# A change to a kernel

A Trainium2 kernel in raw Bass. Each change is traced through the code before it is run; then its result is given, and at the end why.

## The inputs

From the reference program:

~~~python
kernel_name = 'mk_dlrm_tower_d1_rec_r8_6d6032'
~~~

The reference program's inputs, by name, type and shape:

~~~text
dense_ctx: float32 [1024, 16]
ids: int32 [1024, 39]
tbl_0: float32 [12500, 16]
tbl_1: float32 [12500, 16]
tbl_2: float32 [125000, 16]
tbl_3: float32 [125000, 16]
tbl_4: float32 [12500, 16]
tbl_5: float32 [1000, 16]
tbl_6: float32 [12500, 16]
tbl_7: float32 [1000, 16]
tbl_8: float32 [125000, 16]
tbl_9: float32 [1000, 16]
tbl_10: float32 [125000, 16]
tbl_11: float32 [12500, 16]
tbl_12: float32 [12500, 16]
tbl_13: float32 [12500, 16]
tbl_14: float32 [125000, 16]
tbl_15: float32 [1250, 16]
tbl_16: float32 [125000, 16]
tbl_17: float32 [1000, 16]
tbl_18: float32 [1250, 16]
tbl_19: float32 [12500, 16]
tbl_20: float32 [125000, 16]
tbl_21: float32 [1250, 16]
tbl_22: float32 [1250, 16]
tbl_23: float32 [125000, 16]
tbl_24: float32 [125000, 16]
tbl_25: float32 [125000, 16]
tbl_26: float32 [1250, 16]
tbl_27: float32 [125000, 16]
tbl_28: float32 [1000, 16]
tbl_29: float32 [1250, 16]
tbl_30: float32 [1250, 16]
tbl_31: float32 [12500, 16]
tbl_32: float32 [125000, 16]
tbl_33: float32 [1250, 16]
tbl_34: float32 [1250, 16]
tbl_35: float32 [12500, 16]
tbl_36: float32 [1250, 16]
tbl_37: float32 [125000, 16]
tbl_38: float32 [1000, 16]
W_top1: float32 [272, 512]
b_top1: float32 [512]
W_top2: float32 [512, 256]
b_top2: float32 [256]
W_top3: float32 [256, 1]
L0_rec_W0: float32 [128, 1521, 1]
L0_rec_W1: float32 [128, 4992, 1]
~~~

## The kernel

This version passes the check below. Lines that stand in the diff are not repeated here, as marked.

~~~python
from contextlib import ExitStack
# ... lines 2 to 15 stand in the diff
    D = tables[0].shape[1]
    H = w0.shape[0]
    ND = dense.shape[1]
    M1, M2 = w_top2.shape
    TILES = NB // P
# ... lines 21 to 43 stand in the diff
        def bank(name):
            return ctx.enter_context(nc.psum_tensor(name, [P, 512], F32))
# ... lines 46 to 64 stand in the diff
        wt2 = sb("wt2", [P, M1 // P, M2])
        wt3 = sb("wt3", [P, M2 // P])
        bt1 = sb("bt1", [P, M1 // P])
        bt2 = sb("bt2", [P, M2 // P])
# ... lines 69 to 81 stand in the diff
        g_sb = sb("g_sb", [H, GF, P])
        z2 = sb("z2", [H, P])
# ... lines 84 to 93 stand in the diff
        s_w0 = sem("w0_loaded")
        s_w1 = sem("w1_loaded")
        s_dense = sem("dense_loaded")
# ... lines 97 to 113 stand in the diff
        s_htc = sem("h1_t_ready")
        s_xt = sem("x_transposed")
        s_xd = sem("xd_ready")
        s_g = sem("g_done")
        s_gc = sem("g_ready")
        s_l2 = sem("layer2_done")
        s_z2 = sem("z2_ready")
        s_m1 = sem("mlp1_done")
        s_m1c = sem("m1_ready")
        s_m2 = sem("mlp2_done")
        s_m2c = sem("m2_ready")
# ... lines 125 to 151 stand in the diff
            with nc.allow_non_contiguous_dma(reason="biases and the last layer, 1024 numbers, one per partition"):
# ... lines 153 to 183 stand in the diff
                                            bass.IndirectOffsetOnAxis(ap=idx[par][:, f:f + 1], axis=0)
                                            ).then_inc(s_gather[par], 16)
# ... lines 186 to 200 stand in the diff
            dve.tensor_single_scalar(mask[:, 1:2], odd_bit[:, :], D, op=ALU.is_equal).then_inc(s_mask, 1)
            dve.wait_ge(s_mask, 3)
# ... lines 203 to 356 stand in the diff
            pe.wait_ge(s_const, 2)
# ... lines 358 to 371 stand in the diff
                    elif kind == "dense":
                        m = pe.transpose(dst[0:ND, :], dense_in[:, a + i, :], ident[:, :])
# ... lines 374 to 521 stand in the diff
def kernel(**inputs):
    import numpy as _np
    import concourse.bacc as _bacc
    from concourse import mybir as _mybir
    from concourse.bass_utils import run_bass_kernel_spmd as _run
    nc = _bacc.Bacc("TRN2", target_bir_lowering=False, num_devices=1)
    arrays, a = {}, {}
    for name in _INS:
        x = _np.ascontiguousarray(inputs[name])
        arrays[f"in_{name}"] = x
        a[name] = nc.dram_tensor(f"in_{name}", x.shape, _mybir.dt.from_np(x.dtype), kind="ExternalInput").ap()
    n = inputs["ids"].shape[0]
    out = nc.dram_tensor("out_y", (n, 1), _mybir.dt.float32, kind="ExternalOutput").ap()
    build(nc, a["dense_ctx"], a["ids"], [a[t] for t in TABLES], a["W_top1"], a["b_top1"], a["W_top2"], a["b_top2"],
          a["W_top3"], a["L0_rec_W0"], a["L0_rec_W1"], out)
    r = _run(nc, [arrays], core_ids=[0])
    return r.results[0]["out_y"]
~~~

## The check

Each version is built for the chip and then run in the instruction-level simulator with its race detector on. The run must end, and the outputs must be finite and agree with the reference within bounds. A version can fail by a data race, a semaphore race, a deadlock, NaN or inf, wrong values, a read of memory that it has not written, or a refusal by the build. The simulator fills memory that was never written with NaN and refuses most reads of bytes that still belong to an earlier tile.

## Change 1, to the kernel above

~~~diff
--- before.py
+++ after.py
@@ -2,14 +2,16 @@
 import concourse.bass as bass
 from concourse import mybir
 F32 = mybir.dt.float32
-BF16 = mybir.dt.bfloat16
+F32R = mybir.dt.float32r
 I32 = mybir.dt.int32
 ALU = mybir.AluOpType
 ACT = mybir.ActivationFunctionType
 P = 128
-PARTS = 3
 SHIFTS = 3
-RING = 4
+LAG = 2
+PROD_RING = 3
+PART_RING = 2
+SLOTS = 4
 BATCHES = (6, 5, 5)
 def build(nc, dense, ids, tables, w_top1, b_top1, w_top2, b_top2, w_top3, w0, w1, out):
     NB, NF = ids.shape
@@ -21,23 +23,35 @@
     KR = SHIFTS * NF
     NSHIFT = NF // 2 + 1
     CHUNKS = -(-NSHIFT // SHIFTS)
-    rows = [min(SHIFTS, NSHIFT - SHIFTS * j) * NF for j in range(CHUNKS)]
+    shifts = [min(SHIFTS, NSHIFT - SHIFTS * j) for j in range(CHUNKS)]
+    rows = [n * NF for n in shifts]
     COL = 512
     SB = COL // D
     BLOCKS = P // SB
+    HALF = 2 * COL
+    NP = 2 * CHUNKS
     GROUPS = P // 8
     GF = NF + 1
-    PT = BLOCKS * CHUNKS
-    assert NF % 2 == 1 and D == 16 and H == P and TILES % 2 == 0 and PT % RING == 0
-    items = [("A", 0)]
-    for c in range(BLOCKS):
-        for j in range(CHUNKS):
-            items.append(("B", c, j))
-            if j == 2 and c + 1 < BLOCKS:
-                items.append(("A", c + 1))
-    NI = len(items)
-    assert NI % 2 == 0
-    item_at = {it: n for n, it in enumerate(items)}
+    assert NF % 2 == 1 and D == 16 and H == P and TILES % 2 == 0 and TILES >= 6
+    steps = [("m1", 0), ("XT", 0), ("XT", 1), ("L1", 0), ("L1", 1)]
+    steps += [("HT", k) for k in range(4)] + [("L1", 2), ("L1", 3), ("m2", 0), ("L1", 4), ("L1", 5), ("m3", 0)]
+    steps += [("G", i) for i in range(4)] + [("L1", 6), ("L1", 7)] + [("G", i) for i in range(4, 8)]
+    steps += [("L1", 8), ("L1", 9)] + [("G", i) for i in range(8, 12)] + [("L1", 10), ("L1", 11)]
+    steps += [("T", k) for k in range(4)] + [("L2", 0), ("L1", 12), ("L1", 13)]
+    TILE_OF = {"T": 1, "XT": 0, "L1": 0, "HT": -1, "G": -1, "L2": -1, "m1": -2, "m2": -2, "m3": -2}
+    PER = {"T": 4, "XT": 2, "HT": 4, "G": 12, "L2": 1, "m1": 1, "m2": 1}
+    jobs = [s for s in steps if s[0] not in ("L1", "m3")]
+    bank_of = {job: n % 4 for n, job in enumerate(jobs)}
+    tail_steps = [("m1", -1)] + [("HT", k) for k in range(4)] + [("m2", -1)]
+    tail_steps += [("G", i) for i in range(4)] + [("m3", -1)] + [("G", i) for i in range(4, 12)]
+    tail_steps += [("L2", 0), ("m1", 0), ("m2", 0), ("m3", 0)]
+    tail_bank, turn = {}, 0
+    for name, i in tail_steps:
+        tail_bank[name, i] = tail_bank["m2", i] if name == "m3" else turn % 4
+        turn += name != "m3"
+    def present(name, has1, has2, more):
+        off = TILE_OF[name]
+        return more if off == 1 else off == 0 or (has1 if off == -1 else has2)
     with ExitStack() as ctx:
         def sb(name, shape, dt=F32):
             return ctx.enter_context(nc.sbuf_tensor(name, shape, dt))
@@ -46,19 +60,14 @@
         def sem(name):
             return ctx.enter_context(nc.semaphore(name))
         ident = sb("ident", [P, P])
-        ident_bf = sb("ident_bf", [P, P], BF16)
-        wrap = sb("wrap", [KR, 2 * NF], BF16)
-        select = sb("select", [KR, CHUNKS, SHIFTS, NF], BF16)
-        replicate = sb("replicate", [KR, SHIFTS, NF], BF16)
+        begun = sb("begun", [1, 1])
         part_no = sb("part_no", [P, 1], I32)
         odd_bit = sb("odd_bit", [P, 1], I32)
         mask = sb("mask", [P, 2])
-        w0_raw = sb("w0_raw", [H, NF, NF])
-        w0_cols = sb("w0_cols", [H, NF, 2 * NF])
         w0_rows = sb("w0_rows", [H, 2 * NF, NF])
         w0_pairs = sb("w0_pairs", [H, NSHIFT, NF])
-        w0_t = sb("w0_t", [KR, CHUNKS, H])
-        w1_raw = sb("w1_raw", [H, NF, H])
+        w0_hi = sb("w0_hi", [KR, CHUNKS, H], F32R)
+        w0_lo = sb("w0_lo", [KR, CHUNKS, H], F32R)
         w1_t = sb("w1_t", [P, NF, H])
         wt1 = sb("wt1", [P, 2, M1])
         wt1_dense = sb("wt1_dense", [ND, M1])
@@ -69,13 +78,12 @@
         dense_in = sb("dense_in", [P, TILES, ND])
         dense_t = sb("dense_t", [ND, NB])
         idx = [sb(f"idx{p}", [P, NF], I32) for p in range(2)]
-        emb = [sb(f"emb{p}", [P, NF, D]) for p in range(2)]
-        begun = sb("begun", [1, 1])
-        rest = sb("rest", [P, D, NF])
-        split = sb("split", [P, D, PARTS, NF], BF16)
-        x3 = sb("x3", [KR, P, D], BF16)
-        xa = sb("xa", [KR, P, D])
-        prod = sb("prod", [KR, RING, COL])
+        emb = [sb(f"emb{p}", [P, KR, D]) for p in range(2)]
+        xa = [sb(f"xa{p}", [KR, P, D]) for p in range(2)]
+        shifted = sb("shifted", [P, SLOTS, P * D])
+        prod = sb("prod", [KR, PROD_RING, HALF])
+        p_hi = sb("p_hi", [KR, PART_RING, HALF], F32R)
+        p_lo = sb("p_lo", [KR, PART_RING, HALF], F32R)
         h1 = sb("h1", [H, P, D])
         h1_t = sb("h1_t", [P, GROUPS, H])
         xd = sb("xd", [P, GROUPS, 2, GF])
@@ -84,10 +92,11 @@
         m1 = sb("m1", [P, M1 // P, P])
         m2 = sb("m2", [P, M2 // P, P])
         y = sb("y", [1, NB])
-        b_ex = [bank(f"b_ex{i}") for i in range(2)]
-        b_h = bank("b_h")
-        b_m = bank("b_m")
-        b_g = [bank(f"b_g{i}") for i in range(4)]
+        raw = shifted[:, :, :].rearrange("p s n -> p (s n)")
+        w1_raw = raw[0:H, 0:NF * H].rearrange("h (f q) -> h f q", f=NF)
+        w0_cols = raw[0:H, NF * H:NF * H + 2 * NF * NF].rearrange("h (f q) -> h f q", f=NF)
+        b_h = [bank(f"b_h{i}") for i in range(BLOCKS)]
+        b_r = [bank(f"b_r{i}") for i in range(4)]
         s_ids = [sem(f"ids_loaded{p}") for p in range(2)]
         s_gather = [sem(f"gathered{p}") for p in range(2)]
         s_begun = sem("gather_begun")
@@ -97,17 +106,18 @@
         s_mlpw = sem("mlp_weights_loaded")
         s_zero = sem("pool_zeroed")
         s_const = sem("pool_consts")
-        s_sel = sem("select_ready")
         s_mask = sem("mask_ready")
         s_w0v = sem("w0_pairs_step")
         s_prep = sem("prep_transposed")
         s_prepped = sem("prep_copied")
-        s_split = sem("split_step")
-        s_t3 = sem("parts_transposed")
-        s_x3 = sem("x3_ready")
-        s_ex = sem("expanded")
+        s_w0lo = sem("w0_lo_ready")
+        s_emb3 = sem("emb_tripled")
+        s_t = sem("emb_transposed")
         s_xa = sem("xa_ready")
+        s_shift = [sem(f"shifted{k}") for k in range(SLOTS)]
         s_prod = sem("product_ready")
+        s_hi = sem("hi_ready")
+        s_lo = sem("lo_ready")
         s_l1 = sem("product_used")
         s_h1 = sem("h1_ready")
         s_ht = sem("h1_transposed")
@@ -125,27 +135,32 @@
         s_m3 = sem("mlp3_done")
         s_y = sem("y_ready")
         s_out = sem("out_stored")
+        copied = {"T": s_xa, "XT": s_xd, "HT": s_htc, "G": s_gc, "L2": s_z2, "m1": s_m1c, "m2": s_y}
         block = ctx.enter_context(nc.Block())
         prep = [("w0", 0, 4), ("w0", 4, CHUNKS - 5), ("w0", CHUNKS - 1, 1), ("dense", 0, 4), ("dense", 4, 4)]
         prep += [("w1", f, min(4, NF - f)) for f in range(0, NF, 4)]
+        W0_PREPS = 3
         def over_tiles(eng, tile, last):
-            tile(0, 0, False, False)
-            tile(1, 1, True, False)
-            with eng.Fori(1, TILES // 2) as u:
-                tile(2 * u, 0, True, True)
-                tile(2 * u + 1, 1, True, True)
+            tile(0, 0, False, False, True)
+            tile(1, 1, True, False, True)
+            with eng.Fori(1, TILES // 2 - 1) as u:
+                tile(2 * u, 0, True, True, True)
+                tile(2 * u + 1, 1, True, True, True)
+            tile(TILES - 2, 0, True, True, True)
+            tile(TILES - 1, 1, True, True, False)
             last()
+        def slot_uses(j):
+            same = [i for i in range(CHUNKS) if i % SLOTS == j % SLOTS]
+            return sum(shifts[i] for i in same), sum(shifts[i] for i in same if i <= j)
         @block.sync
         def _(sp):
-            def load_ids(t, par, has1, has2):
-                if has2:
-                    sp.wait_ge(s_gather[par], (t - par) * (8 * NF))
+            def load_ids(t, par):
                 sp.dma_start(idx[par][:, :], ids[bass.ds(t * P, P), :]).then_inc(s_ids[par], 16)
-            load_ids(0, 0, False, False)
-            sp.dma_start(w0_raw[:, :, :], w0.rearrange("h (f q) o -> h f (q o)", f=NF)).then_inc(s_w0, 16)
-            load_ids(1, 1, True, False)
+            load_ids(0, 0)
+            sp.dma_start(w0_rows[:, 0:NF, :], w0.rearrange("h (f q) o -> h f (q o)", f=NF)).then_inc(s_w0, 16)
+            load_ids(1, 1)
             sp.dma_start(dense_in[:, :, :], dense.rearrange("(t p) n -> p t n", p=P)).then_inc(s_dense, 16)
-            sp.dma_start(w1_raw[:, :, :], w1.rearrange("h (f q) o -> h f (q o)", f=NF)).then_inc(s_w1, 16)
+            sp.dma_start(w1_raw, w1.rearrange("h (f q) o -> h f (q o)", f=NF)).then_inc(s_w1, 16)
             sp.dma_start(wt1[:, :, :], w_top1[0:2 * P, :].rearrange("(k p) n -> p k n", p=P)).then_inc(s_mlpw, 16)
             sp.dma_start(wt1_dense[:, :], w_top1[2 * P:2 * P + ND, :]).then_inc(s_mlpw, 16)
             sp.dma_start(wt2[:, :, :], w_top2.rearrange("(k p) n -> p k n", p=P)).then_inc(s_mlpw, 16)
@@ -153,31 +168,37 @@
                 sp.dma_start(bt1[:, :], b_top1.rearrange("(k p) -> p k", p=P)).then_inc(s_mlpw, 16)
                 sp.dma_start(bt2[:, :], b_top2.rearrange("(k p) -> p k", p=P)).then_inc(s_mlpw, 16)
                 sp.dma_start(wt3[:, :], w_top3.rearrange("(k p) n -> p (k n)", p=P)).then_inc(s_mlpw, 16)
-            with sp.Fori(1, TILES // 2) as u:
-                load_ids(2 * u, 0, True, True)
-                load_ids(2 * u + 1, 1, True, True)
+            def tile(t, par, has1, has2, more):
+                sp.wait_ge(s_xa, 4 * t + 4)
+                if more and not (isinstance(t, int) and t >= TILES - 2):
+                    sp.wait_ge(s_gather[par], (t - par) * (8 * NF) + 16 * NF)
+                    load_ids(t + 2, par)
+                for j in range(CHUNKS):
+                    if has1 or j >= SLOTS:
+                        last = 2 * (j - SLOTS) + 2 if j >= SLOTS else 2 * (j + (CHUNKS - 1 - j) // SLOTS * SLOTS) + 2 - NP
+                        sp.wait_ge(s_prod, NP * t + last)
+                    for s in range(shifts[j]):
+                        k = SHIFTS * j + s
+                        sp.dma_start(shifted[NF * s:NF * (s + 1), j % SLOTS, :],
+                                     xa[par][k:k + NF, :, :].rearrange("f b d -> f (b d)")).then_inc(s_shift[j % SLOTS], 16)
+            over_tiles(sp, tile, lambda: None)
             sp.wait_ge(s_y, TILES)
             sp.dma_start(out.rearrange("n o -> o n"), y[:, :]).then_inc(s_out, 16)
             sp.wait_ge(s_out, 16)
         @block.gpsimd
         def _(pool):
             pool.memset(ident[:, :], 0.0).then_inc(s_zero, 1)
-            pool.memset(wrap[:, :], 0.0).then_inc(s_zero, 1)
             pool.iota(part_no[:, :], pattern=[[0, 1]], base=0, channel_multiplier=1).then_inc(s_const, 1)
-            pool.wait_ge(s_zero, 2)
+            pool.wait_ge(s_zero, 1)
             pool.affine_select(out=ident[:, :], in_=ident[:, :], compare_op=ALU.not_equal, fill=1.0, base=0,
                                pattern=[[-1, P]], channel_multiplier=1).then_inc(s_const, 1)
-            for n, m in enumerate((-1, 0, 1, 2)):
-                if n:
-                    pool.wait_ge(s_const, n + 2)
-                pool.affine_select(out=wrap[:, :], in_=wrap[:, :], compare_op=ALU.not_equal, fill=1.0,
-                                   base=-NF * m, pattern=[[-1, 2 * NF]], channel_multiplier=1).then_inc(s_const, 1)
-            def gather(t, par, has1, has2):
+            pool.wait_ge(s_const, 2)
+            def gather(t, par, has1, has2, more):
                 if has2:
-                    pool.wait_ge(s_split, 4 * t - 4)
-                pool.wait_ge(s_ids[par], (t - par) * 8 + 16)
+                    pool.wait_ge(s_t, 4 * t - 4)
                 if has1:
                     pool.wait_ge(s_begun, t)
+                pool.wait_ge(s_ids[par], (t - par) * 8 + 16)
                 pool.tensor_tensor(begun[:, :], ident[0:1, 0:1], ident[0:1, 0:1], ALU.add).then_inc(s_begun, 1)
                 for f in range(NF):
                     pool.indirect_dma_start(emb[par][:, f, :], None, tables[f],
@@ -186,15 +207,7 @@
             over_tiles(pool, gather, lambda: None)
         @block.vector
         def _(dve):
-            dve.wait_ge(s_const, 6)
-            dve.tensor_copy(ident_bf[:, :], ident[:, :]).then_inc(s_sel, 1)
-            for j in range(CHUNKS):
-                for s in range(SHIFTS):
-                    k = SHIFTS * j + s
-                    if k <= NF:
-                        dve.tensor_copy(select[:, j, s, :], wrap[:, k:k + NF]).then_inc(s_sel, 1)
-            for s in range(SHIFTS):
-                dve.tensor_copy(replicate[:, s, :], wrap[:, 0:NF]).then_inc(s_sel, 1)
+            dve.wait_ge(s_const, 1)
             dve.tensor_single_scalar(odd_bit[:, :], part_no[:, :], D, op=ALU.bitwise_and).then_inc(s_mask, 1)
             dve.wait_ge(s_mask, 1)
             dve.tensor_single_scalar(mask[:, 0:1], odd_bit[:, :], 0, op=ALU.is_equal).then_inc(s_mask, 1)
@@ -203,154 +216,161 @@
             for c in range(2):
                 dve.tensor_copy(xd[:, :, c, NF], mask[:, c:c + 1].broadcast_to([P, GROUPS])).then_inc(s_mask, 1)
             dve.wait_ge(s_w0, 16)
-            dve.tensor_copy(w0_cols[:, :, 0:NF], w0_raw[:, :, :]).then_inc(s_w0v, 1)
-            dve.tensor_copy(w0_cols[:, :, NF:2 * NF], w0_raw[:, :, :]).then_inc(s_w0v, 1)
-            dve.tensor_copy(w0_rows[:, 0:NF, :], w0_raw[:, :, :]).then_inc(s_w0v, 1)
-            dve.tensor_copy(w0_rows[:, NF:2 * NF, :], w0_raw[:, :, :]).then_inc(s_w0v, 1)
-            dve.wait_ge(s_w0v, 4)
-            fc = w0_cols[:, :, :].rearrange("h f q -> h (f q)")
+            dve.tensor_copy(w0_cols[:, :, 0:NF], w0_rows[:, 0:NF, :]).then_inc(s_w0v, 1)
+            dve.tensor_copy(w0_cols[:, :, NF:2 * NF], w0_rows[:, 0:NF, :]).then_inc(s_w0v, 1)
+            dve.tensor_copy(w0_rows[:, NF:2 * NF, :], w0_rows[:, 0:NF, :]).then_inc(s_w0v, 1)
+            dve.wait_ge(s_w0v, 3)
+            fc = w0_cols.rearrange("h f q -> h (f q)")
             fr = w0_rows[:, :, :].rearrange("h f q -> h (f q)")
             dve.tensor_copy(w0_pairs[:, 0, :], fc[:, 0:(2 * NF + 1) * (NF - 1) + 1:2 * NF + 1]).then_inc(s_w0v, 1)
             for k in range(1, NSHIFT):
                 a = fc[:, k:k + (2 * NF + 1) * (NF - 1) + 1:2 * NF + 1]
                 b = fr[:, NF * k:NF * k + (NF + 1) * (NF - 1) + 1:NF + 1]
                 dve.tensor_tensor(w0_pairs[:, k, :], a, b, ALU.add).then_inc(s_w0v, 1)
-            def split_parts(t, par, has1):
-                x = emb[par][:, :, :].rearrange("p f d -> p d f")
-                dve.wait_ge(s_gather[par], (t - par) * (8 * NF) + 16 * NF)
-                if has1:
-                    dve.wait_ge(s_t3, 2 * t)
-                dve.tensor_copy(split[:, :, 0, :], x).then_inc(s_split, 1)
-                dve.wait_ge(s_split, 4 * t + 1)
-                dve.tensor_tensor(rest[:, :, :], x, split[:, :, 0, :], ALU.subtract).then_inc(s_split, 1)
-                dve.wait_ge(s_split, 4 * t + 2)
-                dve.tensor_copy(split[:, :, 1, :], rest[:, :, :]).then_inc(s_split, 1)
-                dve.wait_ge(s_split, 4 * t + 3)
-                dve.tensor_tensor(split[:, :, 2, :], rest[:, :, :], split[:, :, 1, :], ALU.subtract).then_inc(s_split, 1)
-            def mlp2_out(t):
-                dve.wait_ge(s_m2, t + 1)
-                for k in range(M2 // P):
-                    i = dve.tensor_scalar(m2[:, k, :], b_m[:, k * P:(k + 1) * P], bt2[:, k:k + 1], 0.0, ALU.add, ALU.max)
-                i.then_inc(s_m2c, 1)
-            def mlp3_out(t):
-                dve.wait_ge(s_m3, t + 1)
-                dve.tensor_copy(y[:, bass.ds(t * P, P)], b_m[0:1, 0:P]).then_inc(s_y, 1)
-            def products(t, c, has1):
-                for j in range(CHUNKS):
-                    n, it = c * CHUNKS + j, item_at[("B", c, j)]
+            for i in range(W0_PREPS):
+                _, a, n = prep[i]
+                dve.wait_ge(s_prepped, i + 1)
+                dve.tensor_tensor(w0_lo[0:rows[a], a:a + n, :], b_r[i][0:rows[a], 0:n * P].rearrange("p (j h) -> p j h", h=P),
+                                  w0_hi[0:rows[a], a:a + n, :].bitcast(F32), ALU.subtract).then_inc(s_w0lo, 1)
+            def multiply(t, par, n, has1):
+                j, half = n // 2, n % 2
+                if half == 0:
                     if j == 0:
-                        dve.wait_ge(s_xa, BLOCKS * t + c + 1)
-                    dve.wait_ge(s_ex, NI * t + it + 1)
-                    if has1 or n >= RING:
-                        dve.wait_ge(s_l1, PT * t + n - RING + 1)
-                    K = rows[j]
-                    dve.tensor_tensor(prod[0:K, n % RING, :], xa[0:K, c * SB:(c + 1) * SB, :].rearrange("k b d -> k (b d)"),
-                                      b_ex[it % 2][0:K, :], ALU.mult).then_inc(s_prod, 1)
-            def spread_x(t, has1):
-                for k in range(2):
-                    dve.wait_ge(s_xt, 2 * t + k + 1)
-                    src = b_g[2 + k][:, 0:8 * NF].rearrange("p (g f) -> p g f", f=NF)
-                    for c in range(2):
-                        i = dve.tensor_scalar(xd[:, 8 * k:8 * k + 8, c, 0:NF], src, mask[:, c:c + 1], None, ALU.mult)
-                    i.then_inc(s_xd, 1)
-            def tile(t, par, has1, has2, more=True):
-                products(t, 0, has1)
-                if has2:
-                    mlp2_out(t - 2)
-                products(t, 1, has1)
-                if has2:
-                    mlp3_out(t - 2)
-                products(t, 2, has1)
-                products(t, 3, has1)
-                if more:
-                    split_parts(t + 1, 1 - par, True)
-                spread_x(t, has1)
-            split_parts(0, 0, False)
-            tile(0, 0, False, False)
-            tile(1, 1, True, False)
-            with dve.Fori(1, TILES // 2 - 1) as u:
-                tile(2 * u, 0, True, True)
-                tile(2 * u + 1, 1, True, True)
-            tile(TILES - 2, 0, True, True)
-            tile(TILES - 1, 1, True, True, more=False)
-            for t in (TILES - 2, TILES - 1):
-                mlp2_out(t)
-                mlp3_out(t)
+                        dve.wait_ge(s_xa, 4 * t + 4)
+                    total, upto = slot_uses(j)
+                    dve.wait_ge(s_shift[j % SLOTS], 16 * total * t + 16 * upto)
+                last = n - PROD_RING if n >= PROD_RING else n + (NP - 1 - n) // PROD_RING * PROD_RING - NP
+                if has1 or last >= 0:
+                    dve.wait_ge(s_lo, NP * t + last + 1)
+                K, cols = rows[j], slice(half * HALF, (half + 1) * HALF)
+                dve.tensor_tensor(prod[0:K, n % PROD_RING, :], xa[par][0:K, :, :].rearrange("k b d -> k (b d)")[:, cols],
+                                  shifted[0:K, j % SLOTS, cols], ALU.mult).then_inc(s_prod, 1)
+            def lo_part(t, n, has1):
+                dve.wait_ge(s_hi, NP * t + n + 1)
+                if has1 or n >= PART_RING:
+                    dve.wait_ge(s_l1, NP * t + n - PART_RING + 1)
+                K = rows[n // 2]
+                dve.tensor_tensor(p_lo[0:K, n % PART_RING, :], prod[0:K, n % PROD_RING, :],
+                                  p_hi[0:K, n % PART_RING, :].bitcast(F32), ALU.subtract).then_inc(s_lo, 1)
+            def tile(t, par, has1, has2, more):
+                for n in range(NP + LAG):
+                    if n < NP:
+                        multiply(t, par, n, has1)
+                    if n >= LAG:
+                        lo_part(t, n - LAG, has1)
+            over_tiles(dve, tile, lambda: None)
         @block.scalar
         def _(act):
             for k, (kind, a, n) in enumerate(prep):
                 act.wait_ge(s_prep, k + 1)
+                src = b_r[k % 4][:, 0:n * P]
                 if kind == "w0":
-                    act.activation(w0_t[0:rows[a], a:a + n, :], b_g[k % 4][0:rows[a], 0:n * P].rearrange("p (j h) -> p j h", h=P),
+                    act.activation(w0_hi[0:rows[a], a:a + n, :], src[0:rows[a], :].rearrange("p (j h) -> p j h", h=P),
                                    ACT.Copy).then_inc(s_prepped, 1)
                 elif kind == "dense":
-                    act.activation(dense_t[:, a * P:(a + n) * P], b_g[k % 4][0:ND, 0:n * P], ACT.Copy).then_inc(s_prepped, 1)
+                    act.activation(dense_t[:, a * P:(a + n) * P], src[0:ND, :], ACT.Copy).then_inc(s_prepped, 1)
                 else:
-                    act.activation(w1_t[:, a:a + n, :], b_g[k % 4][:, 0:n * P].rearrange("p (j h) -> p j h", h=P),
+                    act.activation(w1_t[:, a:a + n, :], src.rearrange("p (j h) -> p j h", h=P),
                                    ACT.Copy).then_inc(s_prepped, 1)
             act.wait_ge(s_mlpw, 96)
-            def copy_x3(t, has1):
-                for k in range(2):
-                    act.wait_ge(s_t3, 2 * t + k + 1)
-                    act.activation(x3[:, :, 8 * k:8 * k + 8].rearrange("p b d -> p d b"), b_g[k][0:KR, :].bitcast(BF16).rearrange("p (d b) -> p d b", b=P),
-                                   ACT.Copy).then_inc(s_x3, 1)
-            def copy_xa(t, c, has1):
-                act.wait_ge(s_ex, NI * t + item_at[("A", c)] + 1)
-                if has1:
-                    act.wait_ge(s_prod, PT * t)
-                act.activation(xa[:, c * SB:(c + 1) * SB, :], b_ex[item_at[("A", c)] % 2][0:KR, :].rearrange("p (b d) -> p b d", d=D),
-                               ACT.Copy).then_inc(s_xa, 1)
-            def copy_h1(t, c):
-                act.wait_ge(s_l1, PT * t + CHUNKS * (c + 1))
-                act.activation(h1[:, c * SB:(c + 1) * SB, :], b_h[:, :].rearrange("p (b d) -> p b d", d=D),
-                               ACT.Copy).then_inc(s_h1, 1)
-            def copy_h1_t(t, k):
+            act.wait_ge(s_mask, 3)
+            def triple(t, par):
+                act.wait_ge(s_gather[par], (t - par) * (8 * NF) + 16 * NF)
+                act.activation(emb[par][:, NF:KR, :].rearrange("p (s f) d -> p s (f d)", s=SHIFTS - 1),
+                               emb[par][:, 0:NF, :].rearrange("p f d -> p (f d)").unsqueeze(1).broadcast_to([P, SHIFTS - 1, NF * D]),
+                               ACT.Copy).then_inc(s_emb3, 1)
+            def copy_xa(t, par, k, has):
+                act.wait_ge(s_t, 4 * t + k + 1)
+                if has and k == 0:
+                    act.wait_ge(s_prod, NP * (t - 1))
+                src = b_r[bank_of["T", k]][0:KR, :].rearrange("p (d b) -> p d b", b=P)
+                act.activation(xa[par][:, :, 4 * k:4 * k + 4].rearrange("p b d -> p d b"), src, ACT.Copy).then_inc(s_xa, 1)
+            def hi_part(t, n, has1):
+                act.wait_ge(s_prod, NP * t + n + 1)
+                if has1 or n >= PART_RING:
+                    act.wait_ge(s_l1, NP * t + n - PART_RING + 1)
+                K = rows[n // 2]
+                act.activation(p_hi[0:K, n % PART_RING, :], prod[0:K, n % PROD_RING, :], ACT.Copy).then_inc(s_hi, 1)
+            def copy_h1(t):
+                for c in range(BLOCKS):
+                    act.wait_ge(s_l1, NP * t + NP - 1 + c // 2)
+                    act.activation(h1[:, c * SB:(c + 1) * SB, :], b_h[c][:, :].rearrange("p (b d) -> p b d", d=D),
+                                   ACT.Copy).then_inc(s_h1, 1)
+            def copy_h1_t(t, k, b):
                 act.wait_ge(s_ht, 4 * t + k + 1)
-                act.activation(h1_t[:, 4 * k:4 * k + 4, :], b_g[(2 + k) % 4][:, :].rearrange("p (g h) -> p g h", h=H),
+                act.activation(h1_t[:, 4 * k:4 * k + 4, :], b_r[b][:, :].rearrange("p (g h) -> p g h", h=H),
                                ACT.Copy).then_inc(s_htc, 1)
-            def copy_g(t, b):
-                g0, n = sum(BATCHES[:b]), BATCHES[b]
-                act.wait_ge(s_g, 3 * t + b + 1)
-                for s in range(4):
-                    dst = g_sb[:, :, :].rearrange("q f (g s c) -> q g s c f", s=4, c=2)[:, g0:g0 + n, s]
-                    src = b_g[s][:, 0:n * 2 * GF].rearrange("q (g c f) -> q g c f", c=2, f=GF)
-                    act.activation(dst, src, ACT.Copy).then_inc(s_gc, 1)
-            def mlp1_out(t):
+            def spread_x(t, k, b):
+                act.wait_ge(s_xt, 2 * t + k + 1)
+                src = b_r[b][:, 0:8 * NF].rearrange("p (g f) -> p g f", f=NF)
+                for c in range(2):
+                    i = act.activation(xd[:, 8 * k:8 * k + 8, c, 0:NF], src, ACT.Copy, scale=mask[:, c:c + 1])
+                i.then_inc(s_xd, 1)
+            def copy_g(t, i, b):
+                batch, s = divmod(i, 4)
+                g0, n = sum(BATCHES[:batch]), BATCHES[batch]
+                act.wait_ge(s_g, 12 * t + i + 1)
+                dst = g_sb[:, :, :].rearrange("q f (g s c) -> q g s c f", s=4, c=2)[:, g0:g0 + n, s]
+                src = b_r[b][:, 0:n * 2 * GF].rearrange("q (g c f) -> q g c f", c=2, f=GF)
+                act.activation(dst, src, ACT.Copy).then_inc(s_gc, 1)
+            def mlp1_out(t, b):
                 act.wait_ge(s_m1, t + 1)
                 for k in range(M1 // P):
-                    i = act.activation(m1[:, k, :], b_m[:, k * P:(k + 1) * P], ACT.Relu, bias=bt1[:, k:k + 1])
+                    i = act.activation(m1[:, k, :], b_r[b][:, k * P:(k + 1) * P], ACT.Relu, bias=bt1[:, k:k + 1])
                 i.then_inc(s_m1c, 1)
-            def copy_z2(t):
+            def mlp2_out(t, b):
+                act.wait_ge(s_m2, t + 1)
+                for k in range(M2 // P):
+                    i = act.activation(m2[:, k, :], b_r[b][:, k * P:(k + 1) * P], ACT.Relu, bias=bt2[:, k:k + 1])
+                i.then_inc(s_m2c, 1)
+            def mlp3_out(t, b):
+                act.wait_ge(s_m3, t + 1)
+                act.activation(y[:, bass.ds(t * P, P)], b_r[b][0:1, 0:P], ACT.Copy).then_inc(s_y, 1)
+            def copy_z2(t, b):
                 act.wait_ge(s_l2, t + 1)
-                act.activation(z2[:, :], b_m[:, 0:P], ACT.Copy).then_inc(s_z2, 1)
-            def tile(t, par, has1, has2):
-                copy_x3(t, has1)
-                if has2:
-                    mlp1_out(t - 2)
-                if has1:
-                    copy_h1_t(t - 1, 0)
-                    copy_h1_t(t - 1, 1)
-                copy_xa(t, 0, has1)
-                if has1:
-                    copy_h1_t(t - 1, 2)
-                    copy_h1_t(t - 1, 3)
-                for c in range(BLOCKS - 1):
-                    copy_xa(t, c + 1, has1)
-                    copy_h1(t, c)
-                    if has1:
-                        copy_g(t - 1, c)
-                if has1:
-                    copy_z2(t - 1)
-                copy_h1(t, BLOCKS - 1)
+                act.activation(z2[:, :], b_r[b][:, 0:P], ACT.Copy).then_inc(s_z2, 1)
+            def copy_out(name, i, t, par, b, has):
+                if name == "T":
+                    copy_xa(t, par, i, has)
+                elif name == "XT":
+                    spread_x(t, i, b)
+                elif name == "HT":
+                    copy_h1_t(t, i, b)
+                elif name == "G":
+                    copy_g(t, i, b)
+                elif name == "L2":
+                    copy_z2(t, b)
+                elif name == "m1":
+                    mlp1_out(t, b)
+                elif name == "m2":
+                    mlp2_out(t, b)
+                else:
+                    mlp3_out(t, b)
+            def tile(t, par, has1, has2, more):
+                done = -1
+                parts = 0
+                for name, i in steps:
+                    if name == "L1":
+                        done = i
+                        continue
+                    while parts < min(done + 1 + PART_RING, NP):
+                        hi_part(t, parts, has1)
+                        parts += 1
+                    if not present(name, has1, has2, more):
+                        continue
+                    if name == "T" and i == 0:
+                        triple(t + 1, 1 - par)
+                    b = bank_of["m2" if name == "m3" else name, i]
+                    copy_out(name, i, t + TILE_OF[name], par ^ (TILE_OF[name] & 1), b, has1)
+                assert parts == NP
+                copy_h1(t)
             def tail():
-                t = TILES - 1
-                mlp1_out(t - 1)
-                for k in range(4):
-                    copy_h1_t(t, k)
-                for b in range(3):
-                    copy_g(t, b)
-                copy_z2(t)
-                mlp1_out(t)
+                for name, i in tail_steps:
+                    t = TILES - 1 + (i if name[0] == "m" else 0)
+                    copy_out(name, i, t, 1, tail_bank[name, i], True)
+            triple(0, 0)
+            for k in range(4):
+                copy_xa(0, 0, k, False)
             over_tiles(act, tile, tail)
         @block.tensor
         def _(pe):
@@ -358,14 +378,16 @@
             for k, (kind, a, n) in enumerate(prep):
                 if k >= 4:
                     pe.wait_ge(s_prepped, k - 3)
+                    if k - 4 < W0_PREPS:
+                        pe.wait_ge(s_w0lo, k - 3)
                 if kind == "w0":
-                    pe.wait_ge(s_w0v, 4 + NSHIFT)
+                    pe.wait_ge(s_w0v, 3 + NSHIFT)
                 if kind == "dense":
                     pe.wait_ge(s_dense, 16)
                 if kind == "w1":
                     pe.wait_ge(s_w1, 16)
                 for i in range(n):
-                    dst = b_g[k % 4][:, i * P:(i + 1) * P]
+                    dst = b_r[k % 4][:, i * P:(i + 1) * P]
                     if kind == "w0":
                         r = rows[a + i]
                         m = pe.transpose(dst[0:r, :], w0_pairs[:, :, :].rearrange("h k f -> h (k f)")[:, (a + i) * KR:(a + i) * KR + r], ident[:, :])
@@ -374,148 +396,126 @@
                     else:
                         m = pe.transpose(dst, w1_raw[:, a + i, :], ident[:, :])
                 m.then_inc(s_prep, 1)
-            pe.wait_ge(s_sel, 1 + CHUNKS * SHIFTS + SHIFTS)
             pe.wait_ge(s_prepped, len(prep))
             pe.wait_ge(s_mlpw, 96)
             pe.wait_ge(s_mask, 5)
-            def transpose_parts(t, has1, has2):
-                pe.wait_ge(s_split, 4 * t + 4)
-                if has2:
-                    pe.wait_ge(s_gc, 12 * (t - 1))
-                elif has1:
-                    pass
-                for k in range(2):
-                    for i in range(8):
-                        dst = b_g[k][0:KR, :].bitcast(BF16)[:, i * P:(i + 1) * P]
-                        m = pe.transpose(dst, split[:, 8 * k + i, :, :].rearrange("p a f -> p (a f)"), ident_bf[:, :])
-                    m.then_inc(s_t3, 1)
-            def transpose_h1(t, k):
+            def transpose_emb(t, par, k, b):
+                if k == 0:
+                    pe.wait_ge(s_emb3, t + 1)
+                for i in range(4):
+                    m = pe.transpose(b_r[b][0:KR, i * P:(i + 1) * P], emb[par][:, :, 4 * k + i], ident[:, :])
+                m.then_inc(s_t, 1)
+            def transpose_x(t, par, k, b):
+                for i in range(8):
+                    g = 8 * k + i
+                    src = xa[par][0:NF, 8 * g:8 * g + 8, :].rearrange("f b d -> f (b d)")
+                    m = pe.transpose(b_r[b][:, i * NF:(i + 1) * NF], src, ident[0:NF, 0:NF])
+                m.then_inc(s_xt, 1)
+            def transpose_h1(t, k, b):
+                pe.wait_ge(s_h1, BLOCKS * t + k + 1)
                 for i in range(4):
                     g = 4 * k + i
                     src = h1[:, 8 * g:8 * g + 8, :].rearrange("q b d -> q (b d)")
-                    m = pe.transpose(b_g[(2 + k) % 4][:, i * P:(i + 1) * P], src, ident[:, :])
+                    m = pe.transpose(b_r[b][:, i * P:(i + 1) * P], src, ident[:, :])
                 m.then_inc(s_ht, 1)
-            def expand(t, n, has1):
-                it = items[n]
-                if n < 2:
-                    if n == 0:
-                        pe.wait_ge(s_x3, 2 * t + 2)
-                    if has1:
-                        pe.wait_ge(s_prod, PT * t)
-                else:
-                    old = items[n - 2]
-                    if old[0] == "A":
-                        pe.wait_ge(s_xa, BLOCKS * t + old[1] + 1)
-                    else:
-                        pe.wait_ge(s_prod, PT * t + old[1] * CHUNKS + old[2] + 1)
-                c = it[1]
-                w = replicate[:, :, :] if it[0] == "A" else select[:, it[2], :, :]
-                K = KR if it[0] == "A" else rows[it[2]]
-                pe.matmul(b_ex[n % 2][0:K, :], w.rearrange("p s f -> p (s f)")[:, 0:K],
-                          x3[:, c * SB:(c + 1) * SB, :].rearrange("p b d -> p (b d)"),
-                          start=True, stop=True).then_inc(s_ex, 1)
-            def layer1(t, c, j, has1):
-                n = c * CHUNKS + j
-                if j == 0 and (has1 or c):
-                    pe.wait_ge(s_h1, BLOCKS * t + c)
-                pe.wait_ge(s_prod, PT * t + n + 1)
+            def layer1(t, n, has1):
+                j, half = n // 2, n % 2
+                if j == 0 and has1:
+                    pe.wait_ge(s_h1, BLOCKS * t - BLOCKS + 2 * half + 2)
+                pe.wait_ge(s_lo, NP * t + n + 1)
                 K = rows[j]
-                pe.matmul(b_h[:, :], w0_t[0:K, j, :], prod[0:K, n % RING, :],
-                          start=(j == 0), stop=(j == CHUNKS - 1)).then_inc(s_l1, 1)
-            def contract_d(t, b):
-                if b == 0:
+                passes = [(w0_hi, p_hi), (w0_hi, p_lo), (w0_lo, p_hi)]
+                for i, (w, p) in enumerate(passes):
+                    for c in range(2):
+                        m = pe.matmul(b_h[2 * half + c][:, :], w[0:K, j, :], p[0:K, n % PART_RING, c * COL:(c + 1) * COL],
+                                      start=(j == 0 and i == 0), stop=(j == CHUNKS - 1 and i == 2))
+                m.then_inc(s_l1, 1)
+            def contract_d(t, i, b):
+                batch, s = divmod(i, 4)
+                if i == 0:
                     pe.wait_ge(s_htc, 4 * t + 4)
                     pe.wait_ge(s_xd, 2 * t + 2)
-                else:
-                    pe.wait_ge(s_gc, 12 * t + 4 * b)
-                g0 = sum(BATCHES[:b])
-                for g in range(BATCHES[b]):
-                    for s in range(4):
-                        r = slice(32 * s, 32 * s + 32)
-                        m = pe.matmul(b_g[s][:, g * 2 * GF:(g + 1) * 2 * GF], h1_t[r, g0 + g, :],
-                                      xd[r, g0 + g, :, :].rearrange("p c f -> p (c f)"), start=True, stop=True)
+                g0 = sum(BATCHES[:batch])
+                r = slice(32 * s, 32 * s + 32)
+                for g in range(BATCHES[batch]):
+                    m = pe.matmul(b_r[b][:, g * 2 * GF:(g + 1) * 2 * GF], h1_t[r, g0 + g, :],
+                                  xd[r, g0 + g, :, :].rearrange("p c f -> p (c f)"), start=True, stop=True)
                 m.then_inc(s_g, 1)
-            def layer2(t, first):
+            def layer2(t, b):
                 pe.wait_ge(s_gc, 12 * t + 12)
-                if not first:
-                    pe.wait_ge(s_y, t)
                 for f in range(NF):
-                    m = pe.matmul(b_m[:, 0:P], w1_t[:, f, :], g_sb[:, f, :], start=(f == 0), stop=(f == NF - 1))
+                    m = pe.matmul(b_r[b][:, 0:P], w1_t[:, f, :], g_sb[:, f, :], start=(f == 0), stop=(f == NF - 1))
                 m.then_inc(s_l2, 1)
-            def mlp1(t):
+            def mlp1(t, b):
                 pe.wait_ge(s_z2, t + 1)
                 for k in range(M1 // P):
-                    o, cols = b_m[:, k * P:(k + 1) * P], slice(k * P, (k + 1) * P)
+                    o, cols = b_r[b][:, k * P:(k + 1) * P], slice(k * P, (k + 1) * P)
                     pe.matmul(o, wt1[:, 0, cols], g_sb[:, NF, :], start=True, stop=False)
                     pe.matmul(o, wt1[:, 1, cols], z2[:, :], start=False, stop=False)
                     m = pe.matmul(o, wt1_dense[:, cols], dense_t[:, bass.ds(t * P, P)], start=False, stop=True)
                 m.then_inc(s_m1, 1)
-            def mlp2(t):
+            def mlp2(t, b):
                 pe.wait_ge(s_m1c, t + 1)
                 for k in range(M2 // P):
                     for i in range(M1 // P):
-                        m = pe.matmul(b_m[:, k * P:(k + 1) * P], wt2[:, i, k * P:(k + 1) * P], m1[:, i, :],
+                        m = pe.matmul(b_r[b][:, k * P:(k + 1) * P], wt2[:, i, k * P:(k + 1) * P], m1[:, i, :],
                                       start=(i == 0), stop=(i == M1 // P - 1))
                 m.then_inc(s_m2, 1)
-            def mlp3(t):
+            def mlp3(t, b):
                 pe.wait_ge(s_m2c, t + 1)
                 for i in range(M2 // P):
-                    m = pe.matmul(b_m[0:1, 0:P], wt3[:, i:i + 1], m2[:, i, :], start=(i == 0), stop=(i == M2 // P - 1))
+                    m = pe.matmul(b_r[b][0:1, 0:P], wt3[:, i:i + 1], m2[:, i, :], start=(i == 0), stop=(i == M2 // P - 1))
                 m.then_inc(s_m3, 1)
-            def transpose_x(t):
-                for k in range(2):
-                    for i in range(8):
-                        g = 8 * k + i
-                        src = xa[0:NF, 8 * g:8 * g + 8, :].rearrange("f b d -> f (b d)")
-                        m = pe.transpose(b_g[2 + k][:, i * NF:(i + 1) * NF], src, ident[0:NF, 0:NF])
-                    m.then_inc(s_xt, 1)
-            def tile(t, par, has1, has2):
-                transpose_parts(t, has1, has2)
-                if has2:
-                    mlp1(t - 2)
-                if has1:
-                    pe.wait_ge(s_h1, BLOCKS * t)
-                    pe.wait_ge(s_xd, 2 * t)
-                    transpose_h1(t - 1, 0)
-                    transpose_h1(t - 1, 1)
-                for n in range(2):
-                    expand(t, n, has1)
-                if has1:
-                    transpose_h1(t - 1, 2)
-                    transpose_h1(t - 1, 3)
-                for n in range(2, NI + 2):
-                    if n < NI:
-                        expand(t, n, has1)
-                    if n == NI and has1:
-                        layer2(t - 1, not has2)
-                    done = items[n - 2]
-                    if done[0] == "B":
-                        _, c, j = done
-                        layer1(t, c, j, has1)
-                        if j == CHUNKS - 1 and c < BLOCKS - 1:
-                            if has2 and c == 0:
-                                mlp2(t - 2)
-                            if has2 and c == 1:
-                                mlp3(t - 2)
-                            if has1:
-                                contract_d(t - 1, c)
-                transpose_x(t)
+            def run(name, i, t, par, b):
+                if name == "T":
+                    transpose_emb(t, par, i, b)
+                elif name == "XT":
+                    transpose_x(t, par, i, b)
+                elif name == "HT":
+                    transpose_h1(t, i, b)
+                elif name == "G":
+                    contract_d(t, i, b)
+                elif name == "L2":
+                    layer2(t, b)
+                elif name == "m1":
+                    mlp1(t, b)
+                elif name == "m2":
+                    mlp2(t, b)
+                else:
+                    mlp3(t, b)
+            def wait_free(n, t, has1, has2, more):
+                for m in range(n - 4, -1, -4):
+                    if present(jobs[m][0], has1, has2, more):
+                        name, i = jobs[m]
+                        pe.wait_ge(copied[name], PER[name] * (t + TILE_OF[name]) + i + 1)
+                        return
+                for m in range(len(jobs) - 4 + (n - len(jobs)) % 4, -1, -4):
+                    if has1 and present(jobs[m][0], has2, False, True):
+                        name, i = jobs[m]
+                        pe.wait_ge(copied[name], PER[name] * (t - 1 + TILE_OF[name]) + i + 1)
+                        return
+            def tile(t, par, has1, has2, more):
+                for name, i in steps:
+                    if name == "L1":
+                        layer1(t, i, has1)
+                        continue
+                    if not present(name, has1, has2, more):
+                        continue
+                    if name != "m3":
+                        wait_free(jobs.index((name, i)), t, has1, has2, more)
+                    b = bank_of["m2" if name == "m3" else name, i]
+                    run(name, i, t + TILE_OF[name], par ^ (TILE_OF[name] & 1), b)
             def tail():
-                t = TILES - 1
-                mlp1(t - 1)
-                pe.wait_ge(s_h1, BLOCKS * (t + 1))
-                pe.wait_ge(s_xd, 2 * t + 2)
-                for k in range(4):
-                    transpose_h1(t, k)
-                mlp2(t - 1)
-                contract_d(t, 0)
-                mlp3(t - 1)
-                contract_d(t, 1)
-                contract_d(t, 2)
-                layer2(t, False)
-                mlp1(t)
-                mlp2(t)
-                mlp3(t)
+                last = {bank_of[job]: job for job in jobs if job[0] != "T"}
+                users = {b: (copied[n], PER[n] * (TILES - 1 + TILE_OF[n]) + i + 1) for b, (n, i) in last.items()}
+                for name, i in tail_steps:
+                    t, b = TILES - 1 + (i if name[0] == "m" else 0), tail_bank[name, i]
+                    if name != "m3":
+                        pe.wait_ge(*users[b])
+                        users[b] = (copied[name], PER[name] * t + (0 if name[0] == "m" else i) + 1)
+                    run(name, i, t, 1, b)
+            for k in range(4):
+                transpose_emb(0, 0, k, bank_of["T", k])
             over_tiles(pe, tile, tail)
 TABLES = [f"tbl_{f}" for f in range(39)]
 _INS = ["dense_ctx", "ids"] + TABLES + ["W_top1", "b_top1", "W_top2", "b_top2", "W_top3", "L0_rec_W0", "L0_rec_W1"]
~~~

### Trace

Step 1, the diff by hunk.
- Constants: F32R, LAG 2, PROD_RING 3, PART_RING 2, SLOTS 4; `steps`, `jobs`, `bank_of`, `tail_bank`, `present`.
- Buffers: `w0_hi/lo`, 117-row `emb`, two `xa`, `shifted`, `prod`, `p_hi/p_lo`; `w1_raw` and `w0_cols` alias `shifted`. Banks: `b_h[0..3]`, `b_r[0..3]`.
- Semaphores: `s_emb3`, `s_t`, `s_shift[4]`, `s_hi`, `s_lo`, `s_w0lo`, map `copied`.
- SP issues the shift DMAs and later ids loads; Pool drops `wrap`.
- DVE: w0 low parts, `multiply`, `lo_part`. ACT: `triple`, `copy_xa`, `hi_part`, all PSUM copies.
- PE: prep waits, `transpose_emb`, `transpose_x` moved to the tile's start, three-pass `layer1`, `wait_free`, tail.

Step 2, sizes. The prep names dense tiles 0..7, so TILES = 8 is taken. NF=39, KR=117, CHUNKS=7, NP=14. PSUM: 4+4 banks, exactly eight. `raw` has 8192 columns; 4992+3042 = 8034 are used. `shifted` is 32 KiB; with M1 = 512 and M2 = 256 assumed the sum is about 200,000 B, some 12 KiB under the roughly 208 KiB usable. Space closes under that assumption.

Step 3, aliasing. May a shift DMA overwrite `w1_raw` too early? SP first waits `s_xa` >= 4, `copy_xa(0,...)` follows ACT's prep loop, and that loop waits for all 15 `s_prep` counts, so PE has read both `w1_raw` and `w0_pairs`. Closed by `act.wait_ge(s_prep, k + 1)`.

Step 4, w0 parts. `s_w0v` totals 3+1+19 = 23, equal to `3 + NSHIFT`. DVE reads `b_r[0..2]`; PE reuses them at k=4,5,6 after both `s_prepped` and `s_w0lo` reach k-3. Both readers are covered.

Step 5, shift slots. Slot 0 carries chunks 0 and 4, 6 DMAs a tile. Chunk 4 waits `s_prod` >= 14t+2, so its increments cannot satisfy chunk 0's wait of 96t+48. For the next tile the reuse waits are 14t-4, -2, 0, -6 for j=0..3, matching the last users 4, 5, 6, 3. Source rows end at 19+39 = 58 of 117. Sound.

Step 6, product rings. `prod` slot 0 next tile waits `s_lo` >= 14t-1 (index 12, its last user); slots 1 and 2 wait for 13 and 11. `p_hi/p_lo` wait for `s_l1` of n-2, and `layer1` waits for `s_lo`, which follows `s_hi`. DVE at n=3 needs lo 0, issued at n=2. No cycle appears.

Step 7, PE against ACT in a middle tile. ACT emits hi 0,1 first, then 2,3 before HT0 after L1 0,1, and so on to 12,13 before T0. Each needs only an L1 already ahead on PE. `gather(t+1)` needs `s_t` >= 4t, met earlier. No deadlock is found.

Step 8, PE entering tile 0. PE runs `transpose_emb(0, 0, k, bank_of["T", k])` for k=0..3. There are 25 jobs: m1=0, XT=1,2, HT=3..6, m2=7, G=8..19, T=20..23, L2=24; T therefore uses banks 0,1,2,3. ACT then reads these banks in `copy_xa(0, 0, k, False)` and writes `xa[0]`.
In `tile(0, 0, False, False, True)`, m1 is absent and XT0 is next. Does something hold PE for ACT? `wait_free(1, 0, False, False, True)`: the first range starts at -3 and is empty; the second loop demands `has1`, False. No wait is issued. `transpose_x` contains no wait either.
So PE goes from the T transposes directly to reading `xa[0][0:NF, 8 * g:8 * g + 8, :]` and writing `b_r[1]`.

Step 9, could an earlier wait cover it? The last PE waits are `s_prepped` 15, `s_mlpw` 96, `s_mask` 5 and `s_emb3` >= 1. ACT increments `s_emb3` in `triple(0, 0)`, before any `copy_xa`. None implies `s_xa` > 0. ACT's copy 0 waits only for `s_t` >= 1; copies 1..3 follow. The first wait on PE that reaches them is `s_lo` in L1 0, after both XT steps. Hence two unordered pairs exist: ACT writes `xa[0]` while PE reads it, and ACT reads `b_r[1]` and `b_r[2]` while PE writes them. The Trainium skill states that two engines on one bank and quadrant at once raise `PSUM_COLLISION`. This is unordered on every schedule, and four ACT copies cannot plausibly finish before the adjacent PE transposes.

Step 10, tile 1. XT0 now waits through T1: `s_xa` >= 4*1+1+1 = 6, and XT1 waits 7, while a complete `xa[1]` needs 8. `m1` is absent there, so nothing else supplies 8. `src` merges all 16 d values, including those of copy k=3. The same race recurs, more narrowly.

Step 11, `xd`. In tile t `spread_x(t)` writes the single `xd` buffer, then G for t-1 runs in the same tile. G waits `s_xd` >= 2t, but HT3's bank wait already requires 2t+2. So from tile 1 on, `h1_t` of t-1 is contracted with x of tile t. The old code put `transpose_x(t)` at the tile's end. This is an ordered, deterministic value fault, separate from the race.

Step 12, remaining places. In `layer1`, K=117 or 78, moving 512 columns, and `start` is set only on chunk 0's first pass of each bank: a single open group per bank. `copy_h1` waits 13 and 14, matching L1 12 and 13. m3 shares m2's bank after `s_m2c`, and its reuse waits on `s_y`. The tail's users follow the last non-T jobs. The Trainium skill does not give the precision of float32r passes, so that remains a small open risk.

Step 13, weighing. Two faults stand: the missing `s_xa` wait before XT, met in tile 0, and the overwritten `xd`, which would give wrong numbers from tile 1. The unordered access comes first and exists on every schedule; unwritten `xa` read as NaN would be its symptom. The forecast is a data race between PE and ACT on `xa[0]` or on `b_r[1]`.

Verdict before the run: it fails with a data race (chance of passing: 3 in 100).

### Result

The version produced NaN or inf.

~~~text
NonfiniteError: b_r1 has 6240 nan elements, 15.625%
~~~

## Trying a fix

Steps 8 to 10 found the early read. `b_r1` is `b_r[1]`, the bank of XT 0, where `8 * NF` columns on 128 partitions are 39936 elements; 6240 are the stated 15.625%. Step 11 names the `xd` overwrite. Moving XT behind G cures both; the tail's late m3 is mended too.

~~~diff
--- before.py
+++ after.py
@@ -34,9 +34,9 @@
     GF = NF + 1
     assert NF % 2 == 1 and D == 16 and H == P and TILES % 2 == 0 and TILES >= 6
-    steps = [("m1", 0), ("XT", 0), ("XT", 1), ("L1", 0), ("L1", 1)]
+    steps = [("m1", 0), ("L1", 0), ("L1", 1)]
     steps += [("HT", k) for k in range(4)] + [("L1", 2), ("L1", 3), ("m2", 0), ("L1", 4), ("L1", 5), ("m3", 0)]
     steps += [("G", i) for i in range(4)] + [("L1", 6), ("L1", 7)] + [("G", i) for i in range(4, 8)]
     steps += [("L1", 8), ("L1", 9)] + [("G", i) for i in range(8, 12)] + [("L1", 10), ("L1", 11)]
-    steps += [("T", k) for k in range(4)] + [("L2", 0), ("L1", 12), ("L1", 13)]
+    steps += [("XT", 0), ("XT", 1)] + [("T", k) for k in range(4)] + [("L2", 0), ("L1", 12), ("L1", 13)]
     TILE_OF = {"T": 1, "XT": 0, "L1": 0, "HT": -1, "G": -1, "L2": -1, "m1": -2, "m2": -2, "m3": -2}
     PER = {"T": 4, "XT": 2, "HT": 4, "G": 12, "L2": 1, "m1": 1, "m2": 1}
@@ -44,5 +44,5 @@
     bank_of = {job: n % 4 for n, job in enumerate(jobs)}
     tail_steps = [("m1", -1)] + [("HT", k) for k in range(4)] + [("m2", -1)]
-    tail_steps += [("G", i) for i in range(4)] + [("m3", -1)] + [("G", i) for i in range(4, 12)]
+    tail_steps += [("G", i) for i in range(3)] + [("m3", -1)] + [("G", i) for i in range(3, 12)]
     tail_steps += [("L2", 0), ("m1", 0), ("m2", 0), ("m3", 0)]
     tail_bank, turn = {}, 0
~~~

L1 0 waits for `s_lo`, which follows DVE's wait for `s_xa` at 4t+4, so XT reads a full `xa`. ACT spreads after every `s_g` count of tile t-1. In the tail, G 3 shares bank 1 with m2 and waits for `s_y`; m3 now comes first, so that wait can end. Banks are renumbered and still waited for by `wait_free`; space is unchanged. Float32r accuracy and the scaled ACT copy remain the risks. Chance of passing: 80 in 100.

The patched version passed the check.

The run confirms the patched version as a whole; it was not run on a chip. It cures the early read and the `xd` overwrite by order, through waits already present. One sentence of the try is too wide: in tile 0 `wait_free` issues no wait for XT 0 and XT 1, because no earlier job in their banks is present and `has1` is False. There the banks 2 and 3 are free because L1 0 already waited for `s_lo`, which follows all four `copy_xa`. The patch gives up the change's early place for XT. No run tested the tail hunk alone, so that deadlock rests on the code. A direct `s_xa` wait in `transpose_x` would keep the read of `xa` in order if the steps move again; it would not protect `xd`.

## Why change 1 failed

The deciding rule comes from the code: a wait for a free bank need not show that the input is complete, and here, in tiles 0 and 1, no wait put XT's read of `xa` behind the last `copy_xa`. From tile 2 on, m1's wait for `s_z2` does, since ACT runs `copy_z2(t - 2)` after all of `copy_xa` for tile t. Before the change `transpose_x(t)` stood at the tile's end, behind matmuls that needed products made after `s_xa`, and behind all of `contract_d(t - 1, c)`, so `xd` was safe as well.

The tail's rule is separate: an engine runs its queue in order, so a wait for a result that needs a later instruction of the same queue can never end.

A chip would be harmed: engines synchronise only by semaphores, so stale `xa` could be read. Overlapping access to one bank and quadrant raises `PSUM_COLLISION`, as the Trainium skill's PSUM page states.

The trace in hindsight. Steps 8 and 9 reached the cause. Step 13 went wrong in ranking: it named "unwritten `xa` read as NaN" as a symptom, then forecast the race. In tile 0 `xa[0]` has no older contents, and the check fills unwritten memory with NaN, so NaN was a serious candidate for the first report.

Step 12 says truly that the tail's users follow the last non-T jobs, but it stops there, so Step 13's "Two faults stand" is one short. `tail_bank` gives m2 bank 1 and G0 to G3 banks 2, 3, 0, 1. G3 therefore waits for `s_y` >= 7, while only 6 have been counted after the last tile, and the seventh needs the `mlp3` queued behind G3 on the same engine. By the code that is a deadlock; no run showed it alone. The patched version puts m3 between G2 and G3.

Step 11's `xd` fault is real by the code, though no run isolated it. Step 10's counts 6 and 7 recount correctly.

To carry over. When a generated schedule reuses banks, check separately that each read is ordered after the last write of its input, by its own wait or by an earlier one, and that each rewrite of a buffer is ordered after its last reader. A bank-free wait need not cover the input, and it may be absent in the first tile. Run the tail's bank table too, looking for a wait on a result queued later on the same engine.
